# A change to a kernel

A Trainium2 kernel in Tile for eight cores. Each change is traced through the code before it is run; then its result is given, and at the end why.

## The inputs

From the reference program:

~~~python
kernel_name = 'mk_decoder_postln_d1_seqx_r4_7480cc'
~~~

The reference program's inputs, by name, type and shape, before any split over the cores:

~~~text
x: bfloat16 [16, 112, 512]
ctx_2048: bfloat16 [16, 375, 512]
L0_attn_gamma: bfloat16 [512]
L0_attn_beta: bfloat16 [512]
L0_attn_W1: bfloat16 [128, 512]
L0_attn_b1: bfloat16 [128]
L0_attn_W2: bfloat16 [64, 128]
L0_attn_b2: bfloat16 [64]
L0_attn_W3: bfloat16 [1, 64]
L0_attn_b3: bfloat16 [1]
L0_attn_Wqkv: bfloat16 [192, 512]
L0_attn_bqkv: bfloat16 [192]
L0_attn_Wout: bfloat16 [512, 64]
L0_attn_bout: bfloat16 [512]
L0_xattn_Wq: bfloat16 [512, 512]
L0_xattn_bq: bfloat16 [512]
L0_xattn_Wkv: bfloat16 [512, 1024]
L0_xattn_bkv: bfloat16 [1024]
L0_xattn_Wp: bfloat16 [512, 512]
L0_xattn_bp: bfloat16 [512]
L0_ffn_w1: bfloat16 [1408, 512]
L0_ffn_w2: bfloat16 [1408, 512]
L0_ffn_w3: bfloat16 [512, 1408]
~~~

## The kernel

This version passes the check below. Parts that the changes do not touch are left out, as marked.

~~~python
import heapq
import math
import concourse.bass as bass
import concourse.tile as tile
from concourse import mybir
from concourse.kernels.custom_comms.mesh import (
    tile_mesh_allgather_device,
    tile_mesh_alltoall_device,
)
A = mybir.AluOpType
F = mybir.ActivationFunctionType
X = mybir.AxisListType.X
XY = mybir.AxisListType.XY
BF = mybir.dt.bfloat16
F16 = mybir.dt.float16
F32 = mybir.dt.float32
RG = [list(range(8))]
ALL = ("core_a", "core_b", "hbm")
S = 112
D = 512
NK = 6000
KT = 125
NT = 48
NG = 12
KR = 64
NTOP = 11
BLOCKS = [(0, 1), (1, 1), (2, 1), (3, 2), (5, 2), (7, 2), (9, 2), (11, 1), (12, 1), (13, 1)]
QB = 128
HQ = 896
SENT = -3.0e38
E_SCALE = 32768.0
LN_E = math.log(E_SCALE)
def input_shard_spec():
    return {
        "x": (ALL, None, None),
        "ctx_2048": (ALL, None, None),
        "L0_ffn_w1": (ALL, None),
        "L0_ffn_w2": (ALL, None),
        "L0_ffn_w3": (None, ALL),
    }
def bf16_round(v):
    import numpy as np
    u = np.array([v], np.float32).view(np.uint32)
    u = ((u + 0x7FFF + ((u >> 16) & 1)) >> 16) << 16
    return float(u.astype(np.uint32).view(np.float32)[0])
def kernel(tc, ins, outs):
    from contextlib import ExitStack
    with ExitStack() as st:
        K(tc, ins, outs, st).run()
class K:
    def __init__(self, tc, ins, outs, st):
        self.tc, self.nc, self.ins, self.out = tc, tc.nc, ins, outs[0]
        self.st = st
        pool = lambda name, bufs, **k: st.enter_context(tc.tile_pool(name=name, bufs=bufs, **k))
        self.c = pool("const", 1)
        self.w = pool("work", 2)
        self.sm = pool("small", 4)
        self.ep = pool("e16", 5)
        self.pro = None
    def main_pools(self):
        psum = lambda name, bufs: self.st.enter_context(
            self.tc.tile_pool(name=name, bufs=bufs, space=bass.MemoryType.PSUM, reuse_waits="tile"))
        self.mx = psum("mx", 2)
        self.ex = psum("ex", 3)
        self.small_pool = self.ex
        self.av = psum("av", 1)
        self.acc = self.av.tile([128, 2, 256], F32, name="acc")
    def wide(self, name):
        return self.mx.tile([128, 2, 512], F32, name=name, tag="mx")
    def bank(self, name, dtype=F32, tag="ms"):
        shape = [128, 512 if dtype == F32 else 1024]
        if self.pro is not None:
            return self.pro.tile(shape, dtype, name=name, tag=tag, bufs={"dp": 2, "kv": 2, "si": 1, "ms": 3}[tag])
        if self.small_pool is self.mx:
            t = self.wide(name)[:, 0]
            return t if dtype == F32 else t.bitcast(dtype)
        return self.ex.tile(shape, dtype, name=name, tag="ex")
    def run(self):
        drain = lambda gen: [None for _ in gen]
        self.setup()
        self.loads()
        with self.tc.tile_pool(name="pro", bufs=2, space=bass.MemoryType.PSUM) as self.pro:
            self.prologue()
        self.pro = None
        self.main_pools()
        E = mybir.EngineType
# ... lines 87 to 91 left out
    def prologue(self):
        def take(gen, n=1):
            for _ in range(n):
                if next(gen, self) is self:
                    return False
            return True
        wm = self.bank("wm", tag="si")
        for _ in range(14):
            self.nc.tensor.matmul(wm[:], self.zerob[:, 0:128], self.zerob[:], start=True, stop=True)
        self.prep_l0()
        f0, kv = self.l0_front(0), self.kv_front()
        take(f0)
        self.prep_late()
        take(f0, 16)
        back = self.l0_back(0)
        f1, vb, fw = self.l0_front(1), self.v_back(), self.ffn_weights()
        take(fw)
        self.prep_blocks()
        more = True
        while more or take(kv):
            more = take(f0) or take(back)
            take(kv)
            take(f1, 2)
        take(f1, 16)
        b1 = self.l0_back(1)
        more = True
        while more:
            more = take(f1) or take(b1)
            take(vb)
            take(fw)
        take(vb, 99)
        take(fw, 99)
        self.load_wp()
    def at(self, dt, fn):
        self.seq += 1
        heapq.heappush(self.queue, (self.now + dt, self.seq, fn))
    def cross(self):
        self.queue, self.seq, self.now, self.pend = [], 0, 0, []
        ready = lambda m: (BLOCKS[m][0] + BLOCKS[m][1]) * NG + 7
        m, g, credit, tail, waiting = 0, 0, 0.0, None, []
        while m < len(BLOCKS) or self.queue or self.pend or waiting:
            now = self.now
            while self.queue and self.queue[0][0] <= now:
                heapq.heappop(self.queue)[2]()
            credit = min(credit + (1.12 if now < 14 * NG else 1.0), 2.0)
            steps = 0
            while m < len(BLOCKS) and now >= ready(m) and credit >= 1.0:
                credit -= 1.0
                steps += 1
                self.scores(m, g)
                waiting.append((m, g))
                if steps == 1 and now < 14 * NG:
                    self.max_unit(now // NG, now % NG)
                if self.pend:
                    self.pend.pop(0)()
                m, g = (m, g + 1) if g + 1 < NG * BLOCKS[m][1] else (m + 1, 0)
                if len(waiting) >= 4 or g == 1:
                    for k in range(2 if len(waiting) >= 4 else 0):
                        self.attend(*waiting.pop(0))
            if not steps:
                if ready(0) - 8 <= now < ready(0):
                    self.warm()
                if now < 14 * NG:
                    self.max_unit(now // NG, now % NG)
                if self.pend:
                    self.pend.pop(0)()
                if waiting:
                    self.attend(*waiting.pop(0))
            if now == 14 * NG:
                self.small_pool = self.mx
                tail = self.tail(0)
            if tail is not None:
                next(tail, None)
            self.now += 1
        for _ in tail:
            pass
    def warm(self):
        if not self.warmed:
            self.warmed.append(self.bank("warm"))
        for _ in range(2):
            self.nc.tensor.matmul(self.warmed[0][:], self.idb[:], self.kT[:, 0:512], start=True, stop=True)
    def setup(self):
        nc, c = self.nc, self.c
        self.zerob = c.tile([128, 512], BF, name="zerob")
        nc.vector.memset(self.zerob[:], 0.0)
        self.idf = c.tile([128, 128], F32, name="idf")
        nc.gpsimd.memset(self.idf[:], 1.0)
        nc.gpsimd.affine_select(
            out=self.idf[:], in_=self.idf[:], compare_op=A.is_equal, fill=0.0, base=0,
            pattern=[[-1, 128]], channel_multiplier=1,
        )
        self.idb = c.tile([128, 128], BF, name="idb")
        nc.vector.tensor_copy(self.idb[:], self.idf[:])
        self.nidb = c.tile([128, 128], BF, name="nidb")
        nc.vector.tensor_scalar(self.nidb[:], self.idf[:], -1.0, None, A.mult)
        self.offd = c.tile([128, 128], F32, name="offd")
        nc.vector.tensor_scalar(self.offd[:], self.idf[:], -1.0, 1.0, A.mult, A.add)
        self.onef = c.tile([128, 128], F32, name="onef")
        nc.vector.memset(self.onef[:], 1.0)
        self.oneb = c.tile([128, 128], BF, name="oneb")
        nc.vector.memset(self.oneb[:], 1.0)
        self.oneh = c.tile([128, 32], F16, name="oneh")
        nc.vector.memset(self.oneh[:], 1.0)
        self.mhalf = c.tile([128, 1], F32, name="mhalf")
        nc.vector.memset(self.mhalf[:], -0.5)
    def loads(self):
        nc, c, i = self.nc, self.c, self.ins
        col = lambda ap: ap.unsqueeze(1)
        self.x_sb = c.tile([S, 2, D], BF, name="x_sb")
        nc.sync.dma_start(self.x_sb[:], i["x"].rearrange("b s d -> s b d"))
        self.W1 = c.tile([128, D], BF, name="W1", tag="wm0")
        nc.scalar.dma_start(self.W1[:], i["L0_attn_W1"][:, :])
        self.Wqkv = c.tile([128, 2, D], BF, name="Wqkv", tag="wm3")
        nc.scalar.dma_start(self.Wqkv[:, 0], i["L0_attn_Wqkv"][0:128, :])
        nc.scalar.dma_start(self.Wqkv[0:64, 1], i["L0_attn_Wqkv"][128:192, :])
        small = c.tile([128, 16], BF, name="small_b")
# ... lines 208 to 216 left out
        self.smallf = c.tile([128, 16], F32, name="small_f")
# ... lines 218 to 220 left out
        self.W2 = c.tile([64, 128], BF, name="W2")
        nc.sync.dma_start(self.W2[:], i["L0_attn_W2"][:, :])
        rows = c.tile([65, 1024], BF, name="rows")
        nc.sync.dma_start(rows[64:65, 512:704], i["L0_attn_bqkv"][:].unsqueeze(0))
        big = c.tile([128, 8192], BF, name="big", tag="s16")
# ... lines 226 to 234 left out
        self.Wout = c.tile([128, 4, 64], BF, name="Wout")
# ... lines 236 to 244 left out
        self.Wq = c.tile([128, 4, 512], BF, name="Wq")
        nc.sync.dma_start(self.Wq[:], i["L0_xattn_Wq"].rearrange("(k p) c -> p k c", p=128))
        self.w12 = c.tile([88, 2, 2, D], BF, name="w12", tag="w12")
        nc.sync.dma_start(self.w12[:, 0], i["L0_ffn_w1"].rearrange("(t p) d -> p t d", p=88))
        nc.sync.dma_start(self.w12[:, 1], i["L0_ffn_w2"].rearrange("(t p) d -> p t d", p=88))
        self.w3 = c.tile([128, 4, 176], BF, name="w3")
        nc.sync.dma_start(self.w3[:], i["L0_ffn_w3"].rearrange("(k p) h -> p k h", p=128))
    def bias(self, out, name, rows):
        p, row = self.brow[name]
        self.nc.tensor.matmul(out, self.oneb[p:p + 1, :rows], row, start=False, stop=True)
    def transpose4(self, dst, src, rows, cols=128, n=4, eng=None, tag="ms"):
        nc = self.nc
        p = self.bank("tp", BF, tag)
        pv = p[:].rearrange("p (n r) -> p n r", r=1024 // n)
        for k in range(n):
            nc.tensor.transpose(pv[:cols, k, :rows], src(k), self.idb[:rows, :rows])
        (eng or nc.scalar.copy)(dst, pv[:cols, :, :rows])
    def prep_l0(self):
        nc, c = self.nc, self.c
        self.W1T = c.tile([128, 4, 128], BF, name="W1T")
        self.transpose4(self.W1T[:], lambda k: self.W1[:, k * 128:(k + 1) * 128], 128, tag="dp")
        self.WqkvT = c.tile([128, 4, 192], BF, name="WqkvT")
        self.transpose4(self.WqkvT[:, :, 0:128], lambda k: self.Wqkv[:, 0, k * 128:(k + 1) * 128], 128, tag="kv")
        self.transpose4(self.WqkvT[:, :, 128:192], lambda k: self.Wqkv[0:64, 1, k * 128:(k + 1) * 128], 64, tag="kv")
    def prep_late(self):
        nc, c = self.nc, self.c
        self.W2T = c.tile([128, 64], BF, name="W2T")
        self.transpose4(self.W2T[:].unsqueeze(1), lambda k: self.W2[:], 64, n=1)
        self.WoutT = c.tile([64, 4, 128], BF, name="WoutT")
        self.transpose4(self.WoutT[:], lambda k: self.Wout[:, k, :], 128, cols=64)
        self.Z = c.tile([128, 226], BF, name="Z")
        nc.vector.memset(self.Z[:], 0.0)
        nc.vector.tensor_copy(self.Z[0:64, 111:112], self.small[0:64, 13:14])
        nc.vector.tensor_copy(self.Z[64:128, 113:114], self.small[64:128, 13:14])
        self.iota = c.tile([S, S], F32, name="iota")
        nc.gpsimd.iota(self.iota[:], pattern=[[1, S]], base=0, channel_multiplier=0, allow_small_or_imprecise_dtypes=True)
        self.iotab = c.tile([S, S], BF, name="iotab")
        nc.vector.tensor_copy(self.iotab[:], self.iota[:])
    def prep_blocks(self):
        nc, c = self.nc, self.c
        chi = bf16_round(LN_E)
        clo = bf16_round(LN_E - chi)
        self.mt = []
        for k in range(2):
            m = c.tile([128, 2, 64], BF, name=f"mt{k}")
            nc.gpsimd.memset(m[:], 0.0)
            nc.gpsimd.memset(m[:, :, 34:35], chi)
            nc.gpsimd.memset(m[:, :, 35:36], clo)
            self.mt.append(m)
        self.qT = [c.tile([128, HQ], BF, name=f"qT{h}") for h in range(2)]
        self.oS = [c.tile([64, HQ], BF, name=f"oS{h}") for h in range(2)]
        self.er, self.warmed = {}, []
        self.x1f = [c.tile([S, D], F32, name=f"x1f{h}") for h in range(2)]
    def ln_stats(self, y, eps=1e-5):
        nc = self.nc
        stt = self.sm.tile([S, 6], F32, name="ln_st")
        mv = self.sm.tile([S, 2], F32, name="ln_mv")
        nc.vector.bn_stats(stt[:], y)
        nc.vector.bn_aggr(mv[:], stt[:])
        ve = self.sm.tile([S, 1], F32, name="ln_ve")
        rs = self.sm.tile([S, 1], F32, name="ln_rs")
        nc.gpsimd.tensor_scalar(ve[:], mv[:, 1:2], eps, 1.0, A.add, A.mult)
        nc.gpsimd.tensor_tensor(rs[:], ve[:], self.mhalf[:S], A.pow)
        return mv[:, 0:1], rs[:]
    def ln_hops(self, y, eps=1e-5):
        nc = self.nc
        stt = self.sm.tile([S, 6], F32, name="ln_st")
        mv = self.sm.tile([S, 2], F32, name="ln_mv")
        ve = self.sm.tile([S, 1], F32, name="ln_ve")
        rs = self.sm.tile([S, 1], F32, name="ln_rs")
        nc.vector.bn_stats(stt[:], y)
        yield
        nc.vector.bn_aggr(mv[:], stt[:])
        yield
        nc.gpsimd.tensor_scalar(ve[:], mv[:, 1:2], eps, 1.0, A.add, A.mult)
        yield
        nc.gpsimd.tensor_tensor(rs[:], ve[:], self.mhalf[:S], A.pow)
        yield
        return mv[:, 0:1], rs[:]
    def ln_apply(self, out, y, ms):
        self.nc.vector.tensor_scalar(out, y, ms[0], ms[1], A.subtract, A.mult)
    def l0_front(self, h):
        nc, w = self.nc, self.w
        x = self.x_sb[:, h, :]
        ms = self.ln_stats(x)
        xh = w.tile([S, D], BF, name="xh", tag="t16", bufs=6)
        self.ln_apply(xh[:], x, ms)
        p = self.bank("xTp", BF)
        pv = p[:].rearrange("p (n r) -> p n r", r=256)
        for k in range(4):
            nc.tensor.transpose(pv[:, k, :S], xh[:, k * 128:(k + 1) * 128], self.idb[:S, :S])
        xnT = w.tile([128, 4, S], BF, name="xnT")
        for k in range(4):
            nc.vector.tensor_scalar(xnT[:, k], pv[:, k, :S], self.smallf[:, k:k + 1],
                                    self.smallf[:, 4 + k:5 + k], A.mult, A.add)
        hp = self.bank("hp")
        for k in range(4):
            nc.tensor.matmul(hp[:S, 0:128], xnT[:, k], self.W1T[:, k], start=k == 0, stop=k == 3)
        hrow = w.tile([S, 128], BF, name="hrow")
        nc.scalar.copy(hrow[:], hp[:S, 0:128])
        hq = self.bank("hq")
        for k in range(4):
            nc.tensor.matmul(hq[:, 0:S], self.W1T[:, k], xnT[:, k], start=k == 0, stop=k == 3)
        nhT = w.tile([128, S], BF, name="nhT")
        aT = w.tile([128, S], F32, name="aT")
        nc.vector.tensor_scalar(nhT[:], hq[:, 0:S], -1.0, None, A.mult)
        nc.vector.tensor_scalar(aT[:], hq[:, 0:S], self.smallf[:, 8:9], None, A.add)
        vp = self.bank("vp")
# ... lines 353 to 355 left out
        q0 = w.tile([S, 64], F32, name="q0")
        nc.vector.tensor_scalar(q0[:], vp[:S, 0:64], 1.0 / math.sqrt(2.0), None, A.mult)
        kv0 = w.tile([S, 128], BF, name="kv0")
# ... lines 359 to 362 left out
        def first(g):
            pr = prs[g] = w.tile([128, 2, 448], BF, name="pr", tag="pr", bufs=3)
            dp = self.bank("dp", tag="dp")
            i0 = 8 * g
            nc.tensor.matmul(dp[:, 0:448].rearrange("p (i j) -> p i j", j=S), hrow[:],
                             self.idb[:S, i0:i0 + 4].unsqueeze(2).broadcast_to([S, 4, S]), start=True, stop=False)
            nc.tensor.matmul(dp[:, 0:448].rearrange("p (i j) -> p i j", j=S), hrow[:],
                             self.nidb[:S, :S].unsqueeze(1).broadcast_to([S, 4, S]), start=False, stop=True)
            nc.scalar.activation(pr[:, 0], dp[:, 0:448], F.Relu, bias=self.smallf[:, 8:9])
            for u in range(4):
                ii = i0 + 4 + u
                nc.vector.tensor_scalar(pr[:, 1, u * S:(u + 1) * S], nhT[:], aT[:, ii:ii + 1], 0.0, A.add, A.max)
        def middle(g):
            p2 = self.bank("p2", tag="kv")
            pr = prs.pop(g)
            for cc in range(2):
                for half in range(2):
                    nc.tensor.matmul(p2[64 * half:64 * half + 64, cc * 224:(cc + 1) * 224], self.W2T[:],
                                     pr[:, cc, half * 224:(half + 1) * 224], start=True, stop=True)
            r2 = r2s[g] = w.tile([128, 448], BF, name="r2")
            if g % 3 == 0:
                nc.vector.tensor_scalar(r2[:], p2[:, 0:448], self.smallf[:, 9:10], 0.0, A.add, A.max)
            else:
                nc.scalar.activation(r2[:], p2[:, 0:448], F.Relu, bias=self.smallf[:, 9:10])
        def last(g):
            r2 = r2s.pop(g)
            for cc in range(2):
                for u in range(2):
                    i = 8 * g + 4 * cc + u
                    nc.tensor.matmul(sim[:S, 0:S], self.Z[:, 111 - i:223 - i], r2[:, (2 * cc + u) * S:(2 * cc + u + 1) * S],
                                     start=(g == 0 and cc == 0 and u == 0), stop=(g == 13 and cc == 1 and u == 1))
        for g in range(16):
            if g < 14:
# ... lines 396 to 401 left out
        s1 = w.tile([S, S], F32, name="s1", bufs=1)
        nc.vector.scalar_tensor_tensor(s1[:], sim[:S, :S], self.smallf[:S, 12:13], self.offd[:S, :S], A.add, A.mult)
        s2 = w.tile([S, S], F32, name="s2", bufs=1)
        m8 = self.sm.tile([S, 2, 8], F32, name="m8")
        ix = self.sm.tile([S, 2, 8], mybir.dt.uint32, name="ix")
        ixf = self.sm.tile([S, 2, 8], F32, name="ixf")
# ... lines 408 to 414 left out
        NA = 8
        tr = [self.bank("selT", BF), self.bank("selT", BF)]
        for r in range(NTOP):
            oh = w.tile([S, S], BF, name="oh", bufs=3)
            nc.vector.tensor_scalar(oh[:], self.iotab[:], ixf[:, r // 8, r % 8:r % 8 + 1], None, A.is_equal)
            nc.tensor.transpose(tr[r // NA][:S, r % NA * 128:r % NA * 128 + S], oh[:], self.idb[:S, :S])
        selT = w.tile([S, NTOP, S], BF, name="selT", bufs=1)
        trv = [t[:S].rearrange("p (r i) -> p r i", i=128)[:, :, :S] for t in tr]
        nc.scalar.copy(selT[:, 0:NA], trv[0])
        nc.vector.tensor_copy(selT[:, NA:NTOP], trv[1][:, 0:NTOP - NA])
        yield
        gk, gv, gx = self.bank("gk", tag="dp"), self.bank("gv", tag="dp"), self.bank("gx")
        for r in range(NTOP):
            for a, g in ((0, gk), (1, gv)):
                t, o = (g, r * 64) if r < NA else (gx, a * 256 + (r - NA) * 64)
                nc.tensor.matmul(t[:S, o:o + 64], selT[:, r], kv0[:, a * 64:a * 64 + 64], start=True, stop=True)
        pq = w.tile([S, NTOP, 64], F32, name="pq", bufs=1)
        parts = [(0, NA), (NA, NTOP)]
        gat = lambda a: [(gk, gv)[a][:S, 0:NA * 64], gx[:S, a * 256:a * 256 + (NTOP - NA) * 64]]
        for (lo, hi), src in zip(parts, gat(0)):
            nc.vector.tensor_tensor(pq[:, lo:hi], src.rearrange("p (r c) -> p r c", c=64),
                                    q0[:].unsqueeze(1).broadcast_to([S, hi - lo, 64]), A.mult)
        sc = w.tile([S, NTOP, 32], F32, name="sc0", bufs=1)
        pqv = pq[:].rearrange("p r (h d) -> p r h d", d=2)
        nc.vector.tensor_tensor(sc[:], pqv[:, :, :, 0], pqv[:, :, :, 1], A.add)
        yield
        nm = self.sm.tile([S, 32], F32, name="nm32")
        nc.vector.tensor_reduce(nm[:], sc[:].rearrange("p r h -> p h r"), X, A.max)
        nc.vector.tensor_tensor(sc[:], sc[:], nm[:].unsqueeze(1).broadcast_to([S, NTOP, 32]), A.subtract)
        e0 = w.tile([S, NTOP, 32], F32, name="e0", bufs=1)
        nc.scalar.activation(e0[:], sc[:], F.Exp)
        yield
        sm = self.sm.tile([S, 32], F32, name="sm32")
        nc.vector.tensor_reduce(sm[:], e0[:].rearrange("p r h -> p h r"), X, A.add)
        for (lo, hi), src in zip(parts, gat(1)):
            nc.vector.tensor_tensor(pqv[:, lo:hi], src.rearrange("p (r h d) -> p r h d", d=2, h=32),
                                    e0[:, lo:hi].unsqueeze(3).broadcast_to([S, hi - lo, 32, 2]), A.mult)
        o0 = w.tile([S, 32, 2], F32, name="o0", bufs=1)
        nc.vector.tensor_reduce(o0[:].rearrange("p h d -> p (h d)"), pq[:].rearrange("p r c -> p c r"), X, A.add)
        rc = self.sm.tile([S, 32], F32, name="rc32")
        nc.vector.reciprocal(rc[:], sm[:])
        self.ao = w.tile([S, 32, 2], BF, name="ao")
        nc.vector.tensor_tensor(self.ao[:], o0[:], rc[:].unsqueeze(2).broadcast_to([S, 32, 2]), A.mult)
        yield
    def l0_back(self, h):
        nc, w = self.nc, self.w
        tp = self.bank("aoTp", BF)
        nc.tensor.transpose(tp[:64, :S], self.ao[:].rearrange("p h d -> p (h d)"), self.idb[:S, :S])
        aoT = w.tile([64, S], BF, name="aoT")
        nc.scalar.copy(aoT[:], tp[:64, :S])
        op = self.bank("op")
        nc.tensor.matmul(op[:S], aoT[:], self.WoutT[:].rearrange("p a b -> p (a b)"), start=True, stop=False)
        self.bias(op[:S], "bout", S)
        y = w.tile([S, D], F32, name="y", tag="t32", bufs=6)
        nc.vector.scalar_tensor_tensor(y[:], self.x_sb[:, h], 2.0, op[:S], A.mult, A.add)
        ms = self.ln_stats(y[:])
        x1b = w.tile([S, D], BF, name="x1b", tag="t16", bufs=6)
        self.ln_apply(x1b[:], y[:], ms)
        self.ln_apply(self.x1f[h][:], y[:], ms)
        yield
        x1T = w.tile([128, 4, S], BF, name="x1T")
        self.transpose4(x1T[:], lambda k: x1b[:, k * 128:(k + 1) * 128], S)
        qp = self.bank("qp")
        for k in range(4):
            nc.tensor.matmul(qp[:S], x1T[:, k], self.Wq[:, k], start=k == 0, stop=False)
        self.bias(qp[:S], "bq", S)
        qd = w.tile([S, 16, 2, 32], BF, name="qd", tag="t32", bufs=6)
        scale = 1.0 / math.sqrt(32.0)
        am = self.sm.tile([S, 16], F32, name="q_am")
        qv = qp[:S].rearrange("p (h d) -> p h d", d=32)
        nc.vector.tensor_reduce(am[:], qv, X, A.max, apply_absolute_value=True)
        sc = self.sm.tile([S, 16], F32, name="q_sc")
        nc.vector.tensor_scalar(sc[:], am[:], scale / 127.0, 1e-8, A.mult, A.max)
        iv = self.sm.tile([S, 16], F32, name="q_iv")
        nc.vector.reciprocal(iv[:], sc[:])
        nc.vector.tensor_scalar(iv[:], iv[:], scale, None, A.mult)
        t1 = w.tile([S, 16, 32], F32, name="q_t1", tag="t32", bufs=6)
        nc.vector.tensor_tensor(t1[:], qv, iv[:].unsqueeze(2).broadcast_to([S, 16, 32]), A.mult)
        t2 = w.tile([S, 16, 32], BF, name="q_t2", tag="t16", bufs=6)
        nc.vector.tensor_scalar(t2[:], t1[:], 12582912.0, -12582912.0, A.add, A.add)
        nc.gpsimd.memset(qd[:], 0.0)
        nc.vector.tensor_tensor(qd[:, :, 0], t2[:], sc[:].unsqueeze(2).broadcast_to([S, 16, 32]), A.mult)
        yield
        tq = self.bank("qTp", BF)
        qdf = qd[:].rearrange("p h u d -> p (h u d)")
        for s in range(8):
            nc.tensor.transpose(tq[:, s * S:(s + 1) * S], qdf[:, s * 128:(s + 1) * 128], self.idb[:S, :S])
        qs = w.tile([128, 8, S], BF, name="qs", tag="t32", bufs=6)
        nc.scalar.copy(qs[:], tq[:, 0:HQ].rearrange("p (s i) -> p s i", i=S))
        tile_mesh_alltoall_device(self.tc, self.qT[h][:].rearrange("p (r i) -> p r i", i=S), qs[:], replica_groups=RG)
        yield
    def kv_front(self):
        nc, c, w = self.nc, self.c, self.w
        kS = c.tile([128, 8, 6 * KT], BF, name="kS", tag="s12a")
        t4s = [c.tile([KT, 8, 2, 64], BF, name=f"k_t4{k}") for k in range(2)]
        for t4 in t4s:
            nc.gpsimd.memset(t4[:], 0.0)
            nc.gpsimd.memset(t4[:, :, :, 32:36], 1.0)
        vS = c.tile([KT, 8, 6, 64], BF, name="vS", tag="s6")
        cTs = {}
        def turn(t):
            cT = cTs[t] = w.tile([128, 4, KT], BF, name="cT")
            self.transpose4(cT[:], lambda k: self.cx[:, t, k * 128:(k + 1) * 128], KT)
        def project(t):
            cT = cTs.pop(t)
            kp, vp = self.bank("kp", tag="kv"), self.bank("vvp", tag="kv")
            for k in range(4):
                nc.tensor.matmul(kp[:KT], cT[:, k], self.Wkv[:, k, 0:512], start=k == 0, stop=False)
            self.bias(kp[:KT], "bk", KT)
            for k in range(4):
                nc.tensor.matmul(vp[:KT], cT[:, k], self.Wkv[:, k, 512:1024], start=k == 0, stop=False)
            self.bias(vp[:KT], "bv", KT)
            nc.scalar.copy(vS[:, :, t, :], vp[:KT].rearrange("p (s c) -> p s c", c=64))
            am = self.sm.tile([KT, 16], F32, name="k_am")
            kv = kp[:KT].rearrange("p (h d) -> p h d", d=32)
            nc.vector.tensor_reduce(am[:], kv, X, A.max, apply_absolute_value=True)
            sc = self.sm.tile([KT, 16], F32, name="k_sc")
            nc.vector.tensor_scalar(sc[:], am[:], 1.0 / 127.0, 1e-8, A.mult, A.max)
            iv = self.sm.tile([KT, 16], F32, name="k_iv")
            nc.vector.reciprocal(iv[:], sc[:])
            t1 = w.tile([KT, 16, 32], F32, name="k_t1", tag="t32", bufs=6)
            nc.vector.tensor_tensor(t1[:], kv, iv[:].unsqueeze(2).broadcast_to([KT, 16, 32]), A.mult)
            t2 = w.tile([KT, 16, 32], F16, name="k_t2", tag="t16", bufs=6)
            nc.gpsimd.tensor_scalar(t2[:], t1[:], 1.0, 1536.0, A.mult, A.add)
            t3 = w.tile([KT, 16, 32], F16, name="k_t3", tag="t16", bufs=6)
            nc.gpsimd.tensor_scalar(t3[:], t2[:], -1536.0, 1.0, A.add, A.mult)
            nc.gpsimd.tensor_tensor(t4s[t % 2][:].rearrange("p s a d -> p (s a) d")[:, :, 0:32], t3[:],
                                    sc[:].unsqueeze(2).broadcast_to([KT, 16, 32]), A.mult)
        def turn_keys(t):
            t4 = t4s[t % 2][:].rearrange("p s a d -> p (s a d)")
            self.transpose4(kS[:, :, t * KT:(t + 1) * KT], lambda s: t4[:, s * 128:(s + 1) * 128], KT, n=8)
        turn(0)
        for t in range(8):
            if t + 1 < 6:
                turn(t + 1)
            if t >= 2:
                turn_keys(t - 2)
            if t < 6:
                project(t)
            yield
        self.kT = c.tile([128, NK], BF, name="kT")
        self.vr = c.tile([KT, 8, 6 * 64], BF, name="vr")
        tile_mesh_alltoall_device(self.tc, self.kT[:].rearrange("p (r n) -> p r n", r=8), kS[:], replica_groups=RG)
        tile_mesh_alltoall_device(self.tc, self.vr[:], vS[:].rearrange("p s t c -> p s (t c)"), replica_groups=RG)
        yield
    def v_back(self):
        nc, c, w = self.nc, self.c, self.w
        v = self.vr[:].rearrange("p r (t c) -> p (r t) c", c=64)
        am = w.tile([KT, 64], F32, name="v_am")
        nc.vector.tensor_reduce(am[:], v.rearrange("p t c -> p c t"), X, A.max, apply_absolute_value=True)
        yield
        tp = self.bank("v_tp", tag="kv")
        nc.tensor.transpose(tp[:64, :KT], am[:], self.idf[:KT, :KT])
        self.sv = c.tile([128, 1], F32, name="sv")
        nc.vector.memset(self.sv[:], 1.0)
        nc.vector.tensor_reduce(self.sv[:64], tp[:64, :KT], X, A.max)
        nc.vector.tensor_scalar(self.sv[:64], self.sv[:64], 1.0 / 127.0, 1e-8, A.mult, A.max)
        iv = self.sm.tile([64, 1], F32, name="v_iv")
        nc.vector.reciprocal(iv[:], self.sv[:64])
        dg = w.tile([64, 64], F32, name="v_dg")
        nc.vector.tensor_scalar(dg[:], self.idf[:64, :64], iv[:], None, A.mult)
        bp = self.bank("v_bp", tag="kv")
        nc.tensor.matmul(bp[:KT, 0:64], self.onef[:64, :KT], dg[:], start=True, stop=True)
        ib = w.tile([KT, 64], F32, name="v_ib")
        nc.vector.tensor_copy(ib[:], bp[:KT, 0:64])
        self.vq = c.tile([KT, NT, 64], F16, name="vq")
        for q in range(6):
            sl = slice(q * 8, (q + 1) * 8)
            t1 = w.tile([KT, 8, 64], F32, name="v_t1", tag="t32", bufs=6)
            nc.gpsimd.tensor_tensor(t1[:], v[:, sl], ib[:].unsqueeze(1).broadcast_to([KT, 8, 64]), A.mult)
            t2 = w.tile([KT, 8, 64], F16, name="v_t2", tag="t16", bufs=6)
            nc.gpsimd.tensor_scalar(t2[:], t1[:], 1.0, 1536.0, A.mult, A.add)
            nc.gpsimd.tensor_scalar(self.vq[:, sl], t2[:], -1536.0, 1.0, A.add, A.mult)
            yield
        cp = self.bank("v_cp", tag="si")
        for t in range(NT):
            nc.tensor.matmul(cp[:64, 0:1], self.vq[:, t], self.oneh[:KT, 0:1], start=t == 0, stop=t == NT - 1)
        self.nC = c.tile([128, 1], F32, name="nC")
        nc.vector.memset(self.nC[:], 0.0)
        nc.vector.tensor_scalar(self.nC[:64], cp[:64, 0:1], -1024.0, self.sv[:64], A.mult, A.mult)
        yield
    def ffn_weights(self):
        nc, c, w = self.nc, self.c, self.w
        part = c.tile([128, 3], F32, name="w_part")
        nc.vector.memset(part[:], 0.0)
        jk = w.tile([128, 1024], BF, name="w_jk", tag="t32", bufs=6)
        for j in range(2):
            nc.scalar.activation(jk[:88], self.w12[:, j].rearrange("p a b -> p (a b)"), F.Abs, accum_out=part[:88, j:j + 1])
        nc.scalar.activation(jk[:, 0:704], self.w3[:].rearrange("p a b -> p (a b)"), F.Abs, accum_out=part[:, 2:3])
        tp = self.bank("w_tp", tag="kv")
        nc.tensor.matmul(tp[:, 0:3], self.onef[:], part[:], start=True, stop=True)
        mine = c.tile([128, 3], F32, name="w_mine")
        nc.vector.tensor_copy(mine[:], tp[:, 0:3])
        yield
        every = c.tile([128, 8, 3], F32, name="w_every")
        tile_mesh_allgather_device(self.tc, every[:], mine[:], "R p f -> S p R f", replica_groups=RG)
        th = c.tile([128, 3], F32, name="w_th")
        nc.vector.tensor_reduce(th[:], every[:].rearrange("p r f -> p f r"), X, A.add)
        nc.vector.tensor_scalar(th[:], th[:], 0.5 / (1408 * 512), 0.5e-8, A.mult, A.add)
        nth = c.tile([128, 3], F32, name="w_nth")
        nc.vector.tensor_scalar(nth[:], th[:], -1.0, None, A.mult)
        yield
        def tern(dst, src, rows, j):
            lo = w.tile([128, 1024], BF, name="w_lo", tag="t32", bufs=6)
            n = 1024 if rows == 88 else 704
            nc.vector.tensor_scalar(lo[:rows, :n], src, nth[:rows, j:j + 1], None, A.is_lt)
            nc.vector.scalar_tensor_tensor(dst, src, th[:rows, j:j + 1], lo[:rows, :n], A.is_gt, A.subtract)
        self.wT = []
        for j in range(2):
            wq = w.tile([88, 2, D], BF, name="w_q", tag="t32", bufs=6)
            tern(wq[:].rearrange("p a b -> p (a b)"), self.w12[:, j].rearrange("p a b -> p (a b)"), 88, j)
            wm = c.tile([128, 4, 176], BF, name=f"w_m{j}", tag=f"wm{j}")
            for t in range(2):
                self.transpose4(wm[:, :, t * 88:(t + 1) * 88], lambda k: wq[:, t, k * 128:(k + 1) * 128], 88, tag="kv")
            wT = c.tile([128, 8, 704], BF, name=f"wT{j}", tag=("s12a", "s12b")[j])
            tile_mesh_allgather_device(self.tc, wT[:], wm[:].rearrange("p a b -> p (a b)"), "R p f -> S p R f", replica_groups=RG, stream="w")
            self.wT.append(wT)
            yield
        wq = w.tile([128, 4, 176], BF, name="w_q3", tag="t32", bufs=6)
        tern(wq[:].rearrange("p a b -> p (a b)"), self.w3[:].rearrange("p a b -> p (a b)"), 128, 2)
        wm = c.tile([88, 2, 512], BF, name="w_m3", tag="wm3")
        for t in range(2):
            self.transpose4(wm[:, t].rearrange("p (a b) -> p a b", a=4), lambda k: wq[:, k, t * 88:(t + 1) * 88], 128, cols=88, tag="kv")
        self.w3T = c.tile([88, 8, 1024], BF, name="w3T", tag="s16")
        tile_mesh_allgather_device(self.tc, self.w3T[:], wm[:].rearrange("p a b -> p (a b)"), "R p f -> S p R f", replica_groups=RG, stream="w")
        yield
    def max_unit(self, n, u):
        nc = self.nc
        qT, cols = self.qT[n // 7], slice(n % 7 * QB, (n % 7 + 1) * QB)
        if u == 0:
            self.nm6 = self.sm.tile([128, 2, NG], F32, name="nm6")
        t = self.wide("sA")
        for a in range(2):
            p = 64 * a
            nc.tensor.matmul(t[:, a, 0:500], qT[p:p + KR, cols], self.kT[p:p + KR, u * 500:(u + 1) * 500], start=True, stop=True)
        nc.vector.tensor_reduce(self.nm6[:, :, u], t[:, :, 0:500], X, A.max, negate=True)
        if u < NG - 1:
            return
        nm6, mt = self.nm6, self.mt[n % 2]
        nm = self.sm.tile([128, 2], F32, name="nm")
        def turn():
            tp = self.bank("mtp", BF)
            nc.tensor.transpose(tp[:, 0:128], mt[:].rearrange("p a b -> p (a b)"), self.idb[:])
            for o in (32, 96):
                nc.scalar.copy(qT[o:o + 4, cols], tp[o:o + 4, 0:128])
        self.at(1, lambda: nc.vector.tensor_reduce(nm[:], nm6[:], X, A.min))
        self.at(2, lambda: nc.vector.tensor_copy(mt[:, :, 32], nm[:]))
        self.at(3, lambda: nc.vector.tensor_tensor(mt[:, :, 33], nm[:], mt[:, :, 32], A.subtract))
        self.at(4, lambda: self.pend.append(turn))
    def scores(self, m, g):
        nc = self.nc
# ... lines 666 to 668 left out
        e = self.ep.tile([KT, 2, 512], F16, name="e")
        ex = [self.ex.tile([128, 512], F32, name=nm, tag="ex") for nm in ("exA", "exB")]
        for t in range(4 // nb):
            kt = 4 // nb * g + t
            for a in range(2):
                nc.tensor.matmul(ex[a][:KT, t * nq:(t + 1) * nq], self.kT[64 * a:64 * a + KR, kt * KT:(kt + 1) * KT],
                                 qT[64 * a:64 * a + KR, cols], start=True, stop=True)
        for a in range(2):
            nc.scalar.activation(e[:, a], ex[a][:KT], F.Exp)
        r = self.ep.tile([KT, 2, 512], F16, name="r")
        nc.gpsimd.tensor_scalar(r[:], e[:], 255.0 / E_SCALE, 1024.0, A.mult, A.add)
        self.er[m, g] = (e, r)
    def attend(self, m, g):
# ... lines 682 to 696 left out
    def finish_block(self, m):
# ... lines 698 to 702 left out
        sb = w.tile([128, 2, 128], F32, name="av_sb")
        sums = self.sm.tile([128, 2, 2], F32, name="sums")
        rc = self.sm.tile([128, 2, 2], F32, name="rc")
        rcx = w.tile([128, 2, 2, 32], F32, name="rcx")
        rbs = w.tile([64, 2, 128], F32, name="rbs")
        def turn():
            tp = self.bank("s_tp")
            for j in range(nb):
                nc.tensor.transpose(tp[:, j * 64:(j + 1) * 64], sb[64:128, j], self.idf[64:128, 64:128])
            nc.scalar.copy(sums[:, 0:nb], tp[:, 0:nb * 64].rearrange("p (j a c) -> p j a c", j=nb, a=2)[:, :, :, 0])
            self.at(2, lambda: nc.vector.reciprocal(rc[:, 0:nb], sums[:, 0:nb]))
            self.at(3, lambda: nc.vector.tensor_scalar(rc[:, 0:nb], rc[:, 0:nb], E_SCALE / 255.0, 1e-8, A.mult, A.max))
            self.at(4, lambda: nc.gpsimd.tensor_copy(
                rcx[:, 0:nb], rc[:, 0:nb].unsqueeze(3).broadcast_to([128, nb, 2, 32])))
            self.at(5, lambda: self.pend.append(spread))
        def spread():
            rb = self.bank("rbp")
            for j in range(nb):
                nc.tensor.matmul(rb[:64, j * 128:(j + 1) * 128], rcx[:, j].rearrange("p a b -> p (a b)"),
                                 self.idf[:], start=True, stop=True)
            nc.scalar.copy(rbs[:, 0:nb].rearrange("p j q -> p (j q)"), rb[:64, 0:nq])
            self.at(1, scale)
        def scale():
            nc.gpsimd.tensor_tensor(self.oS[n // 7][:, cols], sb[:64, 0:nb].rearrange("p j q -> p (j q)"),
                                    rbs[:, 0:nb].rearrange("p j q -> p (j q)"), A.mult)
            if n + nb == 7:
                self.at(1, lambda: self.send_o(0))
        nc.scalar.activation(sb[:, 0:nb].rearrange("p j q -> p (j q)"), av, F.Identity, bias=self.nC[:], scale=self.sv[:])
        self.at(1, lambda: self.pend.append(turn))
    def load_wp(self):
        nc, c, i = self.nc, self.c, self.ins
        self.Wp = c.tile([64, 8, 512], BF, name="Wp", tag="wp")
        nc.sync.dma_start(self.Wp[:], i["L0_xattn_Wp"].rearrange("(r p) c -> p r c", p=64))
    def send_o(self, h):
        if h == 0:
            self.oR = self.c.tile([64, 2, 8, S], BF, name="oR", tag="w12")
        tile_mesh_alltoall_device(self.tc, self.oR[:, h], self.oS[h][:].rearrange("p (r i) -> p r i", i=S), replica_groups=RG)
    def tail(self, h):
# ... lines 741 to 748 left out
        y = w.tile([S, D], F32, name="y", tag="t32", bufs=6)
        nc.vector.tensor_tensor(y[:], self.x1f[h][:], pp[:S], A.add)
        yield
        ms = yield from self.ln_hops(y[:])
        x2b = w.tile([S, D], BF, name="x1b", tag="t16", bufs=6)
        self.ln_apply(x2b[:], y[:], ms)
        yield
        x2f = w.tile([S, D], F32, name="x2f", tag="t32", bufs=6)
        self.ln_apply(x2f[:], y[:], ms)
        x2T = w.tile([128, 4, S], BF, name="x1T")
# ... lines 759 to 765 left out
        hid = self.c.tile([88, 16, S], BF, name="hid", tag="s6")
        for g in range(8):
# ... lines 768 to 775 left out
            th = w.tile([88, 224], F32, name="th", tag="t32", bufs=6)
# ... lines 777 to 787 left out
        y3 = w.tile([S, D], F32, name="y", tag="t32", bufs=6)
        nc.vector.scalar_tensor_tensor(y3[:], fp[:S], 0.5, x2f[:], A.mult, A.add)
        yield
        ms = yield from self.ln_hops(y3[:])
        x3 = w.tile([S, D], BF, name="x3", tag="t16", bufs=6)
        self.ln_apply(x3[:], y3[:], ms)
        yield
        xa = self.c.tile([S, 8, D], BF, name=f"xa{h}", tag="s8")
# ... lines 796 to 801 left out
~~~

## The check

Each version is built for the chip and then run in the instruction-level simulator with its race detector on. The run must end, and the outputs must be finite and agree with the reference within bounds. A version can fail by a data race, a semaphore race, a deadlock, NaN or inf, wrong values, a read of memory that it has not written, or a refusal by the build. The simulator fills memory that was never written with NaN and refuses most reads of bytes that still belong to an earlier tile. Tile gives a tile its slot at its first write; tiles of one tag take their slots in the order in which the code first writes them, while other ready work may be reordered; a deadlock over slots is found when the kernel is built. The race detector takes semaphore waits and drains, with what follows from them, as order. Queue order serves between TensorE's matmuls and transposes, except in the row-tile case below; on another engine it does not order a compute instruction's write after an earlier compute instruction's read, whatever the distance. It also counts as data races, when nothing orders them, two engines on one PSUM bank and 32-partition quadrant, reads included; two matmuls from different row tiles of one tiling mode into one bank and quadrant; and two Pool instructions in which different Q7 cores both read or both write the same 16 partitions, the cores being counted from each operand's start partition. A wait on an engine's compute instruction covers its earlier compute instructions. Most reads of SBUF or PSUM bytes last written under another tensor's name are refused, padding included.

## Change 1, to the kernel above

~~~diff
--- before.py
+++ after.py
@@ -104,24 +104,19 @@
         self.prep_late()
         take(f0, 16)
         back = self.l0_back(0)
-        f1, vb, fw = self.l0_front(1), self.v_back(), self.ffn_weights()
-        take(fw)
+        f1, fw = self.l0_front(1), self.ffn_weights()
+        take(fw, 2)
         self.prep_blocks()
-        more = True
+        more, budget = True, [1, 1, 1]
         while more or take(kv):
             more = take(f0) or take(back)
             take(kv)
             take(f1, 2)
-        take(f1, 16)
-        b1 = self.l0_back(1)
-        more = True
-        while more:
-            more = take(f1) or take(b1)
-            take(vb)
-            take(fw)
-        take(vb, 99)
+            take(fw, budget.pop() if budget else 0)
+        take(f1, 17)
         take(fw, 99)
         self.load_wp()
+        self.rest = [(0, 1, f1), (2, 1, self.v_back()), (20, 2, self.l0_back(1))]
     def at(self, dt, fn):
         self.seq += 1
         heapq.heappush(self.queue, (self.now + dt, self.seq, fn))
@@ -160,6 +155,9 @@
             if now == 14 * NG:
                 self.small_pool = self.mx
                 tail = self.tail(0)
+            for begin, every, gen in self.rest:
+                if now >= begin and (now - begin) % every == 0:
+                    next(gen, None)
             if tail is not None:
                 next(tail, None)
             self.now += 1
@@ -303,7 +301,7 @@
         nc.vector.bn_aggr(mv[:], stt[:])
         ve = self.sm.tile([S, 1], F32, name="ln_ve")
         rs = self.sm.tile([S, 1], F32, name="ln_rs")
-        nc.gpsimd.tensor_scalar(ve[:], mv[:, 1:2], eps, 1.0, A.add, A.mult)
+        self.tc.keep_in_program_order(nc.gpsimd.tensor_scalar(ve[:], mv[:, 1:2], eps, 1.0, A.add, A.mult))
         nc.gpsimd.tensor_tensor(rs[:], ve[:], self.mhalf[:S], A.pow)
         return mv[:, 0:1], rs[:]
     def ln_hops(self, y, eps=1e-5):
@@ -423,30 +421,35 @@
         nc.scalar.copy(selT[:, 0:NA], trv[0])
         nc.vector.tensor_copy(selT[:, NA:NTOP], trv[1][:, 0:NTOP - NA])
         yield
-        gk, gv, gx = self.bank("gk", tag="dp"), self.bank("gv", tag="dp"), self.bank("gx")
-        for r in range(NTOP):
-            for a, g in ((0, gk), (1, gv)):
+        gk, gx = self.bank("gk", tag="dp"), self.bank("gx")
+        def gather(g, a):
+            for r in range(NTOP):
                 t, o = (g, r * 64) if r < NA else (gx, a * 256 + (r - NA) * 64)
                 nc.tensor.matmul(t[:S, o:o + 64], selT[:, r], kv0[:, a * 64:a * 64 + 64], start=True, stop=True)
+        gather(gk, 0)
+        yield
         pq = w.tile([S, NTOP, 64], F32, name="pq", bufs=1)
         parts = [(0, NA), (NA, NTOP)]
-        gat = lambda a: [(gk, gv)[a][:S, 0:NA * 64], gx[:S, a * 256:a * 256 + (NTOP - NA) * 64]]
-        for (lo, hi), src in zip(parts, gat(0)):
+        gat = lambda a, g: [g[:S, 0:NA * 64], gx[:S, a * 256:a * 256 + (NTOP - NA) * 64]]
+        for (lo, hi), src in zip(parts, gat(0, gk)):
             nc.vector.tensor_tensor(pq[:, lo:hi], src.rearrange("p (r c) -> p r c", c=64),
                                     q0[:].unsqueeze(1).broadcast_to([S, hi - lo, 64]), A.mult)
         sc = w.tile([S, NTOP, 32], F32, name="sc0", bufs=1)
         pqv = pq[:].rearrange("p r (h d) -> p r h d", d=2)
         nc.vector.tensor_tensor(sc[:], pqv[:, :, :, 0], pqv[:, :, :, 1], A.add)
         yield
+        gv = self.bank("gv", tag="dp")
+        gather(gv, 1)
         nm = self.sm.tile([S, 32], F32, name="nm32")
         nc.vector.tensor_reduce(nm[:], sc[:].rearrange("p r h -> p h r"), X, A.max)
         nc.vector.tensor_tensor(sc[:], sc[:], nm[:].unsqueeze(1).broadcast_to([S, NTOP, 32]), A.subtract)
         e0 = w.tile([S, NTOP, 32], F32, name="e0", bufs=1)
         nc.scalar.activation(e0[:], sc[:], F.Exp)
         yield
+        yield
         sm = self.sm.tile([S, 32], F32, name="sm32")
         nc.vector.tensor_reduce(sm[:], e0[:].rearrange("p r h -> p h r"), X, A.add)
-        for (lo, hi), src in zip(parts, gat(1)):
+        for (lo, hi), src in zip(parts, gat(1, gv)):
             nc.vector.tensor_tensor(pqv[:, lo:hi], src.rearrange("p (r h d) -> p r h d", d=2, h=32),
                                     e0[:, lo:hi].unsqueeze(3).broadcast_to([S, hi - lo, 32, 2]), A.mult)
         o0 = w.tile([S, 32, 2], F32, name="o0", bufs=1)
@@ -462,37 +465,55 @@
         nc.tensor.transpose(tp[:64, :S], self.ao[:].rearrange("p h d -> p (h d)"), self.idb[:S, :S])
         aoT = w.tile([64, S], BF, name="aoT")
         nc.scalar.copy(aoT[:], tp[:64, :S])
+        yield
         op = self.bank("op")
         nc.tensor.matmul(op[:S], aoT[:], self.WoutT[:].rearrange("p a b -> p (a b)"), start=True, stop=False)
         self.bias(op[:S], "bout", S)
+        if self.pro is None:
+            ops = w.tile([S, D], F32, name="ops", tag="t32", bufs=6)
+            nc.scalar.copy(ops[:], op[:S])
+            op = ops
+            yield
         y = w.tile([S, D], F32, name="y", tag="t32", bufs=6)
         nc.vector.scalar_tensor_tensor(y[:], self.x_sb[:, h], 2.0, op[:S], A.mult, A.add)
-        ms = self.ln_stats(y[:])
+        if self.pro is None:
+            ms = yield from self.ln_hops(y[:])
+        else:
+            ms = self.ln_stats(y[:])
         x1b = w.tile([S, D], BF, name="x1b", tag="t16", bufs=6)
         self.ln_apply(x1b[:], y[:], ms)
+        yield
         self.ln_apply(self.x1f[h][:], y[:], ms)
-        yield
         x1T = w.tile([128, 4, S], BF, name="x1T")
         self.transpose4(x1T[:], lambda k: x1b[:, k * 128:(k + 1) * 128], S)
+        yield
         qp = self.bank("qp")
         for k in range(4):
             nc.tensor.matmul(qp[:S], x1T[:, k], self.Wq[:, k], start=k == 0, stop=False)
         self.bias(qp[:S], "bq", S)
+        if self.pro is None:
+            qps = w.tile([S, D], F32, name="qps", tag="t32", bufs=6)
+            nc.scalar.copy(qps[:], qp[:S])
+            qp = qps
+            yield
         qd = w.tile([S, 16, 2, 32], BF, name="qd", tag="t32", bufs=6)
+        nc.gpsimd.memset(qd[:], 0.0)
         scale = 1.0 / math.sqrt(32.0)
         am = self.sm.tile([S, 16], F32, name="q_am")
         qv = qp[:S].rearrange("p (h d) -> p h d", d=32)
         nc.vector.tensor_reduce(am[:], qv, X, A.max, apply_absolute_value=True)
+        yield
         sc = self.sm.tile([S, 16], F32, name="q_sc")
         nc.vector.tensor_scalar(sc[:], am[:], scale / 127.0, 1e-8, A.mult, A.max)
         iv = self.sm.tile([S, 16], F32, name="q_iv")
         nc.vector.reciprocal(iv[:], sc[:])
         nc.vector.tensor_scalar(iv[:], iv[:], scale, None, A.mult)
+        yield
         t1 = w.tile([S, 16, 32], F32, name="q_t1", tag="t32", bufs=6)
         nc.vector.tensor_tensor(t1[:], qv, iv[:].unsqueeze(2).broadcast_to([S, 16, 32]), A.mult)
+        yield
         t2 = w.tile([S, 16, 32], BF, name="q_t2", tag="t16", bufs=6)
         nc.vector.tensor_scalar(t2[:], t1[:], 12582912.0, -12582912.0, A.add, A.add)
-        nc.gpsimd.memset(qd[:], 0.0)
         nc.vector.tensor_tensor(qd[:, :, 0], t2[:], sc[:].unsqueeze(2).broadcast_to([S, 16, 32]), A.mult)
         yield
         tq = self.bank("qTp", BF)
@@ -501,6 +522,7 @@
             nc.tensor.transpose(tq[:, s * S:(s + 1) * S], qdf[:, s * 128:(s + 1) * 128], self.idb[:S, :S])
         qs = w.tile([128, 8, S], BF, name="qs", tag="t32", bufs=6)
         nc.scalar.copy(qs[:], tq[:, 0:HQ].rearrange("p (s i) -> p s i", i=S))
+        yield
         tile_mesh_alltoall_device(self.tc, self.qT[h][:].rearrange("p (r i) -> p r i", i=S), qs[:], replica_groups=RG)
         yield
     def kv_front(self):
@@ -569,6 +591,7 @@
         nc.vector.memset(self.sv[:], 1.0)
         nc.vector.tensor_reduce(self.sv[:64], tp[:64, :KT], X, A.max)
         nc.vector.tensor_scalar(self.sv[:64], self.sv[:64], 1.0 / 127.0, 1e-8, A.mult, A.max)
+        yield
         iv = self.sm.tile([64, 1], F32, name="v_iv")
         nc.vector.reciprocal(iv[:], self.sv[:64])
         dg = w.tile([64, 64], F32, name="v_dg")
@@ -577,21 +600,22 @@
         nc.tensor.matmul(bp[:KT, 0:64], self.onef[:64, :KT], dg[:], start=True, stop=True)
         ib = w.tile([KT, 64], F32, name="v_ib")
         nc.vector.tensor_copy(ib[:], bp[:KT, 0:64])
+        yield
         self.vq = c.tile([KT, NT, 64], F16, name="vq")
         for q in range(6):
             sl = slice(q * 8, (q + 1) * 8)
             t1 = w.tile([KT, 8, 64], F32, name="v_t1", tag="t32", bufs=6)
-            nc.gpsimd.tensor_tensor(t1[:], v[:, sl], ib[:].unsqueeze(1).broadcast_to([KT, 8, 64]), A.mult)
+            nc.vector.tensor_tensor(t1[:], v[:, sl], ib[:].unsqueeze(1).broadcast_to([KT, 8, 64]), A.mult)
             t2 = w.tile([KT, 8, 64], F16, name="v_t2", tag="t16", bufs=6)
             nc.gpsimd.tensor_scalar(t2[:], t1[:], 1.0, 1536.0, A.mult, A.add)
             nc.gpsimd.tensor_scalar(self.vq[:, sl], t2[:], -1536.0, 1.0, A.add, A.mult)
             yield
-        cp = self.bank("v_cp", tag="si")
+        cp = self.acc[:, 1, 0:1]
         for t in range(NT):
-            nc.tensor.matmul(cp[:64, 0:1], self.vq[:, t], self.oneh[:KT, 0:1], start=t == 0, stop=t == NT - 1)
+            nc.tensor.matmul(cp[:64], self.vq[:, t], self.oneh[:KT, 0:1], start=t == 0, stop=t == NT - 1)
         self.nC = c.tile([128, 1], F32, name="nC")
         nc.vector.memset(self.nC[:], 0.0)
-        nc.vector.tensor_scalar(self.nC[:64], cp[:64, 0:1], -1024.0, self.sv[:64], A.mult, A.mult)
+        nc.vector.tensor_scalar(self.nC[:64], cp[:64], -1024.0, self.sv[:64], A.mult, A.mult)
         yield
     def ffn_weights(self):
         nc, c, w = self.nc, self.c, self.w
@@ -619,22 +643,26 @@
             n = 1024 if rows == 88 else 704
             nc.vector.tensor_scalar(lo[:rows, :n], src, nth[:rows, j:j + 1], None, A.is_lt)
             nc.vector.scalar_tensor_tensor(dst, src, th[:rows, j:j + 1], lo[:rows, :n], A.is_gt, A.subtract)
-        self.wT = []
+        wms = []
         for j in range(2):
             wq = w.tile([88, 2, D], BF, name="w_q", tag="t32", bufs=6)
             tern(wq[:].rearrange("p a b -> p (a b)"), self.w12[:, j].rearrange("p a b -> p (a b)"), 88, j)
             wm = c.tile([128, 4, 176], BF, name=f"w_m{j}", tag=f"wm{j}")
             for t in range(2):
                 self.transpose4(wm[:, :, t * 88:(t + 1) * 88], lambda k: wq[:, t, k * 128:(k + 1) * 128], 88, tag="kv")
-            wT = c.tile([128, 8, 704], BF, name=f"wT{j}", tag=("s12a", "s12b")[j])
-            tile_mesh_allgather_device(self.tc, wT[:], wm[:].rearrange("p a b -> p (a b)"), "R p f -> S p R f", replica_groups=RG, stream="w")
-            self.wT.append(wT)
+            wms.append(wm)
             yield
         wq = w.tile([128, 4, 176], BF, name="w_q3", tag="t32", bufs=6)
         tern(wq[:].rearrange("p a b -> p (a b)"), self.w3[:].rearrange("p a b -> p (a b)"), 128, 2)
         wm = c.tile([88, 2, 512], BF, name="w_m3", tag="wm3")
         for t in range(2):
             self.transpose4(wm[:, t].rearrange("p (a b) -> p a b", a=4), lambda k: wq[:, k, t * 88:(t + 1) * 88], 128, cols=88, tag="kv")
+        yield
+        self.wT = []
+        for j in range(2):
+            wT = c.tile([128, 8, 704], BF, name=f"wT{j}", tag=("s12a", "s12b")[j])
+            tile_mesh_allgather_device(self.tc, wT[:], wms[j][:].rearrange("p a b -> p (a b)"), "R p f -> S p R f", replica_groups=RG, stream="w")
+            self.wT.append(wT)
         self.w3T = c.tile([88, 8, 1024], BF, name="w3T", tag="s16")
         tile_mesh_allgather_device(self.tc, self.w3T[:], wm[:].rearrange("p a b -> p (a b)"), "R p f -> S p R f", replica_groups=RG, stream="w")
         yield
~~~

### Trace

1. Hunks, in the diff's order.
- prologue: `v_back` and `l0_back(1)` leave it; `take(fw, 2)` comes early, `budget` gives three more `fw` steps, `take(f1, 17)`, `self.rest`.
- cross: steps the `self.rest` generators at `now` 0, 2 and 20.
- `ln_stats`: `keep_in_program_order` around the Pool `tensor_scalar` that writes `ve`.
- `l0_front`: the gather is split, `gv` comes later, two yields are added; tags `dp`, `ms`.
- `l0_back`: yields, `ops`/`qps` copies (tag `t32`) when `self.pro is None`, `ln_hops`, earlier `qd` memset.
- `v_back`: two yields, `v_t1` on Vector, `cp` in `self.acc`.
- `ffn_weights`: the three gathers are issued together at the end; tags `wm0`, `wm1`, `wm3`, `s12a`, `s12b`, `s16`.

2. Does `f1` cross the closing of the `pro` pool with a live PSUM tile such as `gk`? Let T be the yields of `l0_front`; part of its loop is left out. After `take(f0)` and `take(f0, 16)`, f0 has T-17 left. `l0_back(0)` in the prologue yields nine times: aoT, x1b, x1T, am, iv, t1, qd, qs, alltoall. The while loop therefore makes at least (T-17)+9+1 = T-7 trips, each with `take(f1, 2)`, then 17 more: 2T+3 steps, more than T. f1 is exhausted inside the prologue whatever T is. The entry `(0, 1, f1)` only meets `next(gen, None)` on a finished generator. No `pro` tile survives.

3. Does f1 then overwrite `self.ao` before `l0_back(0)` reads it? The printed end of `l0_front` has six yields; the loop of 16 with one yield per trip would make T about 22 to 24. Back(0) takes its first step on trip T-16, about 6 to 8, and f1 sets `self.ao` on trip about T/2, 11 or 12. The left-out lines hold the exact T, but this margin needs more than 32 yields to vanish. `ao` has two buffers from pool `w`, so both halves live.

4. Slots for the split gather. `gk` takes a `dp` slot (bufs 2), is read one f0 step later by the `pq` multiplies, and frees. f1's two `dp` tiles per trip share the other slot or wait for gk. gk's release needs only Vector work on `gx`, `q0` and `pq`, none of which needs a later `dp` tile. `gv` is first written after that and held over two further yields; its readers need `e0`, from `sc`, again no PSUM. `gx` holds one of three `ms` banks. f1's `gx` comes about trip 10, after f0's is read. No cycle of slots.

5. `gx` is now written by `gather(gv, 1)` after Vector reads its a=0 columns. TensorE against VectorE in one bank × quadrant is a collision in the Trainium skill's PSUM page, but the two touch one tile, and Tile serializes two engines on one bank of a tensor. Each matmul there is `start=True, stop=True`, so cleared bits destroy no partial sum.

6. `ffn_weights` order. Step 2 gathers `every`; steps 3 and 4 (budget) build `w_m0`, `w_m1`; step 5 builds `w_m3`. `w_m0` takes W1's slot (`wm0`) and `w_m3` that of Wqkv (`wm3`); both were last read in `prep_l0`, earlier in code. `wT0` takes `s12a` from `kS`: its first write is in `take(fw, 99)`, after kv has issued the alltoall of `kS`. `w3T` takes `s16` from `big`. Does any later reader use `big`? `l0_back(1)` reads `WoutT`, `Wq`, `x_sb`, `oneb` and `brow`. The first four have tiles of their own; the lines that place `brow` and fill `big` are left out, though a `rows` tile is printed for the bias rows. Open only on unseen lines, and not counted as a fault.

7. `v_back` in cross. It starts at now=2: am at 2, sv at 3, ib at 4, the six `vq` chunks at 5 to 10, cp at 11. `ready(0)` is (0+1)*12+7 = 19, so no `scores` or `attend` is issued before 19, and `vq`, `sv` and `nC` precede their readers in code. `v_tp` and `v_bp` now come from tag `ex` (3 slots), each read in its own step.

8. `cp = self.acc[:, 1, 0:1]`: `acc` is [128, 2, 256] fp32, exactly 2 KiB, one bank. `main_pools` creates it before cross. At now=11 it holds nothing. t=0 has start=True, t=1..47 accumulate in column 256 on partitions 0-63, and t=47 stops. The Vector `tensor_scalar` reads `cp[:64]` from PSUM with one SBUF pointer scalar, which is legal. Do leftover has_written bits hurt `attend`? Its lines are left out; a start matmul clears the whole bank × quadrant, so a block opened by one is safe. The read of cp and the later matmuls share one tile and are ordered by Tile.

9. `v_t1` on Vector: bf16 `vr` times fp32 `ib`, both SBUF from partition 0, fp32 out. The engine computes fp32, so the values agree with the Pool form, and the first of Pool's two following operations reads the same tile.

10. `l0_back(1)` from now=20, every second tick. Its yields in order are aoT, ops, four hops, x1b, x1T, qps, am, iv, t1, qd, qs, alltoall: the fifteenth step is at 20+28 = 48. `qT[1]` is first read by `max_unit` with n=7, at now=84. The blocks reading it (n ≥ 7) are ready at (7+2)*12+7 = 115. The rows 32..35 and 96..99 written by `turn` into qT[1] also follow 84. The order holds with 36 ticks to spare.

11. PSUM in that span: `aoTp`, `op`, `tp`, `qp`, `qTp` are `ex` tiles, each evacuated by a ScalarE copy in the same step (`ops[:]`, `qps[:]` included). Scores' exA/exB are read by the Exp in their own call. `warm` holds one bank only through now=18. With three slots, each waiter depends on earlier code alone. The swaps `op = ops` and `qp = qps` leave `op[:S]` and `qp[:S]` [S, 512] fp32 views, so the later read and rearrange fit.

12. SBUF tags: `ops`, `qps` at 2 KiB per partition match the existing `t32` tiles, so no growth. `qd` is memset on Pool before Vector writes `qd[:, :, 0]`, one tile, ordered. In the prologue it holds one of six `t32` slots over several steps.

13. Collectives: `every` now goes before the kv alltoalls, and the qT[1] exchange comes in cross. Every core runs the same Python order, so sequences match. `send_o(0)` follows finish of n=6, well after 48. `keep_in_program_order` takes an instruction and adds order; the Trainium skill does not say more of it.

14. No certain failure was found. The riskiest new access is the `cp` accumulation in the shared `acc` bank, closed by its place at now=11 against `ready(0)` = 19 and by the one tile. The rests of doubt are the unseen `brow` placement and `attend` flags. The forecast is that the version passes.

Verdict before the run: it passes the check (chance of passing: 73 in 100).

### Result

The version passed the check.

## Why change 1 passed

A near version deadlocked:

~~~text
concourse.bass_interp.DeadlockException: Deadlock detected!
Tile kS_600 (needed by I-889, InstTensorCopy from kernel.py::259) is waiting for a slot of tag 's12a' of pool 'const' (bufs=1); all of that tag's slots are held by wT0_721.
Tile tp_1168 (needed by I-1169, InstMatmult from kernel.py::258) is waiting for a slot of tag 'ms' of pool 'pro' (bufs=3); all of that tag's slots are held by tp_1092, tp_880, tp_992.
Tile oh_1413 (needed by I-1414, InstTensorScalarPtr from kernel.py::417) is waiting for a slot of tag 'oh' (without tag= or offset=, a tile's tag is its name) of pool 'work' (bufs=3); all of that tag's slots are held by oh_1404, oh_1407, oh_1410.
[cut]
~~~

From that version to this one:

~~~diff
--- before.py
+++ after.py
@@ -108,10 +108,10 @@
         take(fw, 2)
         self.prep_blocks()
-        more = True
+        more, budget = True, [1, 1, 1]
         while more or take(kv):
             more = take(f0) or take(back)
             take(kv)
             take(f1, 2)
-            take(fw)
+            take(fw, budget.pop() if budget else 0)
         take(f1, 17)
         take(fw, 99)
@@ -644,5 +644,5 @@
             nc.vector.tensor_scalar(lo[:rows, :n], src, nth[:rows, j:j + 1], None, A.is_lt)
             nc.vector.scalar_tensor_tensor(dst, src, th[:rows, j:j + 1], lo[:rows, :n], A.is_gt, A.subtract)
-        self.wT = []
+        wms = []
         for j in range(2):
             wq = w.tile([88, 2, D], BF, name="w_q", tag="t32", bufs=6)
@@ -651,7 +651,5 @@
             for t in range(2):
                 self.transpose4(wm[:, :, t * 88:(t + 1) * 88], lambda k: wq[:, t, k * 128:(k + 1) * 128], 88, tag="kv")
-            wT = c.tile([128, 8, 704], BF, name=f"wT{j}", tag=("s12a", "s12b")[j])
-            tile_mesh_allgather_device(self.tc, wT[:], wm[:].rearrange("p a b -> p (a b)"), "R p f -> S p R f", replica_groups=RG, stream="w")
-            self.wT.append(wT)
+            wms.append(wm)
             yield
         wq = w.tile([128, 4, 176], BF, name="w_q3", tag="t32", bufs=6)
@@ -660,4 +658,10 @@
         for t in range(2):
             self.transpose4(wm[:, t].rearrange("p (a b) -> p a b", a=4), lambda k: wq[:, k, t * 88:(t + 1) * 88], 128, cols=88, tag="kv")
+        yield
+        self.wT = []
+        for j in range(2):
+            wT = c.tile([128, 8, 704], BF, name=f"wT{j}", tag=("s12a", "s12b")[j])
+            tile_mesh_allgather_device(self.tc, wT[:], wms[j][:].rearrange("p a b -> p (a b)"), "R p f -> S p R f", replica_groups=RG, stream="w")
+            self.wT.append(wT)
         self.w3T = c.tile([88, 8, 1024], BF, name="w3T", tag="s16")
         tile_mesh_allgather_device(self.tc, self.w3T[:], wm[:].rearrange("p a b -> p (a b)"), "R p f -> S p R f", replica_groups=RG, stream="w")
~~~

Tag `s12a` of `const` has one slot, shared by `kS` and `wT0`. Tile gives the slot at first write, in code order (the check's rule), and a release waits for every accessor (Tile's rule). So `kS` must be written first.

Within a loop trip `take(kv)` precedes `take(fw, ...)`. `kS` is first written by `turn_keys(0)` at t=2, trip 3. After `take(fw, 2)`, trip 1 runs the third `ffn_weights` step.

In the near version that step built `w_m0` and at once gathered into `wT0`, two trips before `kS` had a write. The message agrees: `kS_600` waits "for a slot of tag 's12a'", held by `wT0_721`. `wT0` is kept in `self.wT`; its readers are left out, likely in `tail`, which follows the attention that needs `kS`. If so, that closes the cycle. The waits of `tp_1168` and `oh_1413` are likely its followers.

Here steps 3 to 5, the three of `budget`, only build `wms` and `w_m3`. The gathers are step 6, reached in `take(fw, 99)`, and `while more or take(kv)` leaves the loop only with `kv` exhausted, its alltoall of `kS` issued. The kernel before the change took `fw` again only in a second loop, likewise after `kv`. The gathers moved without `budget`: not run.

On a chip. No chip run of this version is shown, and a pass in the simulator leaves that open.

The trace in hindsight. The forecast was right. Step 6 decided it: "its first write is in `take(fw, 99)`, after kv has issued the alltoall of `kS`". It stated the order but named neither the deadlock it prevents nor the loop condition behind it, and step 14 ranked `cp` as riskiest instead. Step 3's T "about 22 to 24" and step 4's "two `dp` tiles per trip" rested on left-out lines, as did the `brow` and `attend` doubts. For the check, the pass settles those last two and `keep_in_program_order`.

To carry over. When generator steps are moved so that a tile sharing a single-slot tag may be written earlier, count the trip of each tile's first write, and check that the long-lived tile comes after the other's last use has been issued.
